# Re-ordering of the attention TensorE stream: shifted scores alternate row lanes, score units move, and the value product is issued in two column halves

A Trainium2 kernel in raw Bass, reviewed for correctness before it was run.

## The reference

~~~python
import numpy as np
import jax
import jax.numpy as jnp
def _softmax(x, axis=-1):
    return jax.nn.softmax(x, axis=axis)
def _gelu(x):
    return jax.nn.gelu(x, approximate=True)
def _silu(x):
    return jax.nn.silu(x)
def _sigmoid(x):
    return jax.nn.sigmoid(x)
def _layernorm(x, axis=-1, eps=1e-05):
    m = jnp.mean(x, axis=axis, keepdims=True)
    v = jnp.var(x, axis=axis, keepdims=True)
    return (x - m) / jnp.sqrt(v + eps)
def _scatter_add(tgt, idx, src, axis=0):
    return tgt.at[idx].add(src)
def _segment_sum(src, seg, n):
    return jax.ops.segment_sum(src, seg, n)
kernel_name = 'mk_decoder_postln_d1_seqx_r2_ede1ac'
def setup_inputs(seed: int=0):
    np.random.seed(seed)
    _w = jnp.asarray
    def _rec_inputs():
        import jax
        import jax.numpy as jnp
        _rk = jax.random.key(seed)
        x = -0.0003929 + 0.9999 * jax.random.normal(jax.random.fold_in(_rk, 1), (4, 1024, 512), jnp.float32)
        _lenS = 1024 - jax.random.randint(jax.random.fold_in(_rk, 7), (4,), 0, max(1, 1024 // 4) + 1, jnp.int32)
        _lenS2 = 2048 - jax.random.randint(jax.random.fold_in(_rk, 8), (4,), 0, max(1, 2048 // 4) + 1, jnp.int32)
        _ctx_1024P = jax.random.normal(jax.random.fold_in(_rk, 11), (4, 16, 512), jnp.float32)
        _ctx_1024c = jax.random.dirichlet(jax.random.fold_in(_rk, 511), 0.3 * jnp.ones((16,), jnp.float32), (4, 2048))
        _ctx_1024t = jnp.einsum('bsk,bkd->bsd', _ctx_1024c, _ctx_1024P)
        _ctx_1024t = _ctx_1024t * jax.lax.rsqrt(jnp.mean(jnp.square(_ctx_1024t)) + 1e-12) * 0.953939
        ctx_1024 = -1.52775e-05 + 0.999936 * (_ctx_1024t + 0.3 * jax.random.normal(jax.random.fold_in(_rk, 611), (4, 2048, 512), jnp.float32))
        fside_BxSx1_0 = -0.00265932 + 1.00408 * jax.random.normal(jax.random.fold_in(_rk, 12), (4, 1024, 1), jnp.float32)
        return (x, ctx_1024, fside_BxSx1_0)
    x, ctx_1024, fside_BxSx1_0 = _rec_inputs()
    def _L0_attn_setup():
        import jax, jax.numpy as jnp
        import numpy as np
        B, S, F, H = (2, 512, 512, 16)
        def _lin(x, w, b):
            return jnp.einsum('bsf,of->bso', x, w) + b
        key = jax.random.key(seed)
        ks = jax.random.split(key, 16)
        sc = 0.02
        d = {'x': jax.random.normal(ks[0], (B, S, F), jnp.float32)}
        names = ['wq', 'wk', 'wv', 'vq', 'vk', 'vv', 'wo']
        for i, n in enumerate(names):
            d[n + '_w'] = jax.random.normal(ks[1 + 2 * i], (F, F), jnp.float32) * sc
            d[n + '_b'] = jax.random.normal(ks[2 + 2 * i], (F,), jnp.float32) * sc
        return d
    _L0_attn_all = _L0_attn_setup()
    _L0_attn_in = {k: v for k, v in _L0_attn_all.items() if k in ('wq_w', 'wq_b', 'wk_w', 'wk_b', 'wv_w', 'wv_b', 'vq_w', 'vq_b', 'vk_w', 'vk_b', 'vv_w', 'vv_b', 'wo_w', 'wo_b')}
    del _L0_attn_all
    def _L0_xattn_setup():
        import jax, jax.numpy as jnp
        import numpy as np
        from jax import lax
        KERNEL_SIZE = 2
        DILATION = 1
        key = jax.random.key(seed)
        k1, k2, k3, k4, k5 = jax.random.split(key, 5)
        bsz, h_size, seq_len = (8, 512, 512)
        z1ss = jax.random.normal(k1, (bsz, 2 * h_size, seq_len), dtype=jnp.float32)
        uss = jax.random.normal(k2, (bsz, 4 * h_size, seq_len), dtype=jnp.float32)
        z0 = jax.random.normal(k3, (bsz, 2 * h_size, 1), dtype=jnp.float32)
        weight = 0.01 * jax.random.normal(k4, (4 * h_size, h_size, KERNEL_SIZE), dtype=jnp.float32)
        bias = 0.01 * jax.random.normal(k5, (4 * h_size,), dtype=jnp.float32)
        return {'z1ss': z1ss, 'uss': uss, 'z0': z0, 'weight': weight, 'bias': bias}
    _L0_xattn_all = _L0_xattn_setup()
    _L0_xattn_in = {k: v for k, v in _L0_xattn_all.items() if k in ('weight', 'bias')}
    del _L0_xattn_all
    def _L0_ffn_setup():
        import jax, jax.numpy as jnp
        import numpy as np
        B, S, D_IN, D_OUT = (16, 2048, 512, 512)
        ACT_BITS = 8
        QB = float(2 ** (ACT_BITS - 1) - 1)
        key = jax.random.key(seed)
        k1, k2, k3 = jax.random.split(key, 3)
        x = jax.random.normal(k1, (B, S, D_IN), dtype=jnp.float32)
        ternary_weight = jax.random.randint(k2, (D_OUT, D_IN), 0, 3, dtype=jnp.int32)
        bias = jax.random.normal(k3, (D_OUT,), dtype=jnp.float32)
        act_scale = (jnp.max(jnp.abs(x)) / QB).astype(jnp.float32)
        return {'x': x, 'ternary_weight': ternary_weight, 'bias': bias, 'act_scale': act_scale}
    _L0_ffn_all = _L0_ffn_setup()
    _L0_ffn_in = {k: v for k, v in _L0_ffn_all.items() if k in ('ternary_weight', 'bias', 'act_scale')}
    del _L0_ffn_all
    return {'x': x, 'ctx_1024': ctx_1024, 'fside_BxSx1_0': fside_BxSx1_0, 'L0_attn_wq_w': _L0_attn_in['wq_w'], 'L0_attn_wq_b': _L0_attn_in['wq_b'], 'L0_attn_wk_w': _L0_attn_in['wk_w'], 'L0_attn_wk_b': _L0_attn_in['wk_b'], 'L0_attn_wv_w': _L0_attn_in['wv_w'], 'L0_attn_wv_b': _L0_attn_in['wv_b'], 'L0_attn_vq_w': _L0_attn_in['vq_w'], 'L0_attn_vq_b': _L0_attn_in['vq_b'], 'L0_attn_vk_w': _L0_attn_in['vk_w'], 'L0_attn_vk_b': _L0_attn_in['vk_b'], 'L0_attn_vv_w': _L0_attn_in['vv_w'], 'L0_attn_vv_b': _L0_attn_in['vv_b'], 'L0_attn_wo_w': _L0_attn_in['wo_w'], 'L0_attn_wo_b': _L0_attn_in['wo_b'], 'L0_xattn_weight': _L0_xattn_in['weight'], 'L0_xattn_bias': _L0_xattn_in['bias'], 'L0_ffn_ternary_weight': _L0_ffn_in['ternary_weight'], 'L0_ffn_bias': _L0_ffn_in['bias'], 'L0_ffn_act_scale': _L0_ffn_in['act_scale']}
def reference(x, ctx_1024, fside_BxSx1_0, L0_attn_wq_w, L0_attn_wq_b, L0_attn_wk_w, L0_attn_wk_b, L0_attn_wv_w, L0_attn_wv_b, L0_attn_vq_w, L0_attn_vq_b, L0_attn_vk_w, L0_attn_vk_b, L0_attn_vv_w, L0_attn_vv_b, L0_attn_wo_w, L0_attn_wo_b, L0_xattn_weight, L0_xattn_bias, L0_ffn_ternary_weight, L0_ffn_bias, L0_ffn_act_scale):
    import jax
    import jax.numpy as jnp
    def _L0_attn_ref(x, wq_w, wq_b, wk_w, wk_b, wv_w, wv_b, vq_w, vq_b, vk_w, vk_b, vv_w, vv_b, wo_w, wo_b):
        import jax, jax.numpy as jnp
        import numpy as np
        B, S, F, H = (2, 512, 512, 16)
        def _lin(x, w, b):
            return jnp.einsum('bsf,of->bso', x, w) + b
        b, s, f = x.shape
        hc = f // H
        q = _lin(_lin(x, wq_w, wq_b), vq_w, vq_b)
        k = _lin(_lin(x, wk_w, wk_b), vk_w, vk_b)
        v = _lin(_lin(x, wv_w, wv_b), vv_w, vv_b)
        q = q.reshape(b, s, hc, H).transpose(2, 0, 1, 3)
        k = k.reshape(b, s, hc, H).transpose(2, 0, 1, 3)
        v = v.reshape(b, s, hc, H).transpose(2, 0, 1, 3)
        scale = jnp.sqrt(jnp.asarray(H, q.dtype))
        scores = jnp.einsum('cbqh,cbkh->cbqk', q, k) / scale
        attn = jax.nn.softmax(scores, axis=-1)
        o = jnp.einsum('cbqk,cbkh->cbqh', attn, v)
        o = o.reshape(H, b, s, hc).transpose(1, 2, 0, 3).reshape(b, s, f)
        return _lin(o, wo_w, wo_b)
    def _L0_xattn_ref(z1ss, uss, z0, weight, bias):
        import jax, jax.numpy as jnp
        import numpy as np
        from jax import lax
        KERNEL_SIZE = 2
        DILATION = 1
        h_size = z1ss.shape[1] // 2
        z1h, z1c = (z1ss[:, :h_size], z1ss[:, h_size:])
        z0h, z0c0 = (z0[:, :h_size], z0[:, h_size:])
        z0c = jnp.concatenate([z0c0, z1c], axis=2)[:, :, :-1]
        pad = (KERNEL_SIZE - 1) * DILATION
        b = z1h.shape[0]
        hid = jnp.broadcast_to(z0h, (b, h_size, pad))
        xp = jnp.concatenate([hid, z1h], axis=2)
        conv = lax.conv_general_dilated(xp, weight, window_strides=(1,), padding='VALID', rhs_dilation=(DILATION,), dimension_numbers=('NCH', 'OIH', 'NCH'))
        out = uss + conv + bias[None, :, None]
        it, ot, gt, ft = jnp.split(out, 4, axis=1)
        it, ot, gt, ft = (jax.nn.sigmoid(it), jax.nn.sigmoid(ot), jnp.tanh(gt), jax.nn.sigmoid(ft))
        ct = ft * z0c + it * gt
        ht = ot * jnp.tanh(ct)
        return jnp.concatenate([ht, ct], axis=1)
    def _L0_ffn_ref(x, ternary_weight, bias, act_scale):
        import jax, jax.numpy as jnp
        import numpy as np
        B, S, D_IN, D_OUT = (16, 2048, 512, 512)
        ACT_BITS = 8
        QB = float(2 ** (ACT_BITS - 1) - 1)
        scale = jnp.maximum(act_scale, 1e-05)
        x_int = jnp.clip(jnp.round(x / scale), -QB, QB)
        x_dq = jnp.nan_to_num(x_int * scale, nan=0.0, posinf=10000.0, neginf=-10000.0)
        w = ternary_weight.astype(jnp.float32) - 1.0
        return jnp.einsum('bsi,oi->bso', x_dq, w) + bias
    x = _layernorm(x + _L0_attn_ref(x, L0_attn_wq_w, L0_attn_wq_b, L0_attn_wk_w, L0_attn_wk_b, L0_attn_wv_w, L0_attn_wv_b, L0_attn_vq_w, L0_attn_vq_b, L0_attn_vk_w, L0_attn_vk_b, L0_attn_vv_w, L0_attn_vv_b, L0_attn_wo_w, L0_attn_wo_b), axis=-1)
    x = _layernorm(x + _L0_xattn_ref(x, ctx_1024, fside_BxSx1_0, L0_xattn_weight, L0_xattn_bias), axis=-1)
    x = _layernorm(x + _L0_ffn_ref(x, L0_ffn_ternary_weight, L0_ffn_bias, L0_ffn_act_scale), axis=-1)
    return x
_drawn_inputs = setup_inputs
def setup_inputs(seed=0):
    import zlib
    import numpy as np
    out = dict(_drawn_inputs(seed))
    spreads = {}
    factors = {'fside_BxSx1_0': 4.228,
     'L0_attn_wq_w': 8.0,
     'L0_attn_wq_b': 8.0,
     'L0_attn_wk_w': 8.0,
     'L0_attn_wk_b': 200.0,
     'L0_attn_wv_w': 6.848,
     'L0_attn_wv_b': 5.765,
     'L0_attn_vq_w': 8.0,
     'L0_attn_vq_b': 8.0,
     'L0_attn_vk_w': 8.0,
     'L0_attn_vk_b': 200.0,
     'L0_attn_vv_w': 5.189,
     'L0_attn_vv_b': 13.521,
     'L0_attn_wo_w': 3.566,
     'L0_xattn_bias': 21.478,
     'L0_attn_wo_b': 26.159}
    for name, (base, spread) in spreads.items():
        noise = np.random.default_rng([zlib.crc32(name.encode()), seed]).standard_normal(out[name].shape)
        drawn = base * np.exp(spread * noise) if base else spread * noise
        out[name] = jnp.asarray(drawn.astype(out[name].dtype))
    for name, factor in factors.items():
        out[name] = (out[name] * factor).astype(out[name].dtype)
    return out
~~~

## The kernel before

This version passed the check below.

Parts that the change does not touch are left out, as marked.

~~~python
from contextlib import ExitStack
import concourse.bass as bass
from concourse import mybir
from concourse.alu_op_type import AluOpType as ALU
ACT = mybir.ActivationFunctionType
AX_X = mybir.AxisListType.X
F32 = mybir.dt.float32
F32R = mybir.dt.float32r
BF16 = mybir.dt.bfloat16
I32 = mybir.dt.int32
P = 128
B, S, F = 4, 1024, 512
N = B * S
KC = F // P
HEADS, DH = 32, 16
HALF = S // 2
SCALE = 0.25
PARTS = 2
ROWS = 3 * DH
ROWS_SHIFT = ROWS + PARTS
LANE = 64
QT = S // P
VW = 2 * DH
SLOTS = 2 * HEADS
PAIRS = SLOTS // 2
EPS = 1e-5
ROUND = 1.5 * 2.0 ** 23
QB = 127.0
FINITE = 3.0e38
DMA = 16
def combine(nc, block, sem, mem, x, x_t, room, w_nat, v_t, b_cols, vb_cols, bv_cols, vvb_row, w_hi, w_lo, qk_bias, v_bias, comb_out, bias_out):
    BANKS = 6
    GROUPS = 3 * KC
    with ExitStack() as ctx:
        sb = lambda name, shape, dt: ctx.enter_context(nc.sbuf_tensor(name, shape, dt))
# ... lines 36 to 73 left out
        def _(pe):
# ... lines 75 to 77 left out
            def group(s, mt):
                if s * KC + mt >= BANKS:
                    pe.wait_ge(comb_out, s * KC + mt - BANKS + 1)
                for kc in range(KC):
                    mm = term(s, mt, kc)
                mm.then_inc(comb, 1)
            for kc in range(KC):
                pe.wait_ge(first_in[kc], 2 * DMA)
                for mt in range(KC):
                    mm = term(0, mt, kc)
                    if kc == KC - 1:
                        mm.then_inc(comb, 1)
            pe.wait_ge(w_in[1], 2 * KC * DMA)
            for mt in range(KC):
                group(1, mt)
            pe.wait_ge(wide_made, 3)
            for half in range(2):
                for j in range(4):
                    kc = j % 2 * 2 + half
                    mm = nc.tensor.matmul(bank[6][VW * j:VW * j + VW, :], b_wide[j // 2][:, kc, :], vt[j // 2][:, kc, :],
                                          start=(half == 0), stop=(half == 1))
            mm.then_inc(rows_full, 1)
            pe.wait_ge(w_in[2], 2 * KC * DMA)
            for kc in range(KC):
                mm = nc.tensor.matmul(bank[7], bv_wide[:, kc, :], vt[2][:, kc, :],
                                      start=(kc == 0), stop=(kc == KC - 1))
            mm.then_inc(v_bias_made, 1)
            for mt in range(2):
                group(2, mt)
            pe.wait_ge(rows_made, 5)
            for mt in range(KC):
                mm = nc.tensor.matmul(bank[6][:, 2 * mt:2 * mt + 2], rows[:, mt * P:(mt + 1) * P], pick[:],
                                      start=True, stop=True)
            mm.then_inc(bias_made, 1)
            for mt in range(2, KC):
                group(2, mt)
        @block.vector
        def _(dve):
# ... lines 116 to 125 left out
            for g in range(GROUPS):
# ... lines 127 to 139 left out
                if g == GROUPS - 3:
# ... lines 141 to 143 left out
                    for s in range(2):
                        nc.vector.tensor_tensor(qk_bias[:, s, :], by_s[:, s, :], vbc[s][:], ALU.add).then_inc(bias_out, 1)
def load_x_block(sp, x, x_t, i, first):
    sp.dma_start(x["raw"][i][:], x_t.rearrange("(c p) n -> p c n", p=P)[:, :, bass.ds(first, HALF)])\
        .then_inc(x["in"][i], DMA)
def split_x_block(nc, dve, x, i, n, landed):
# ... lines 150 to 152 left out
    nc.vector.tensor_tensor(x["lo"][i][:], x["raw"][i][:], x["hi"][i][:].bitcast(F32), ALU.subtract)\
        .then_inc(x["made"], 1)
def product3(nc, out, terms, first=True, last=True):
    n = 3 * len(terms)
    i = 0
# ... lines 158 to 162 left out
LEAD = 3 * QT
PROJECTED = N // HALF * 3 * KC
OPS = 12 * DMA
MAXES = 2 * PARTS * DMA
def load_op(sp, qk_scr, ops, i, s):
    q, k = [qk_scr[m, :, bass.ds(s * DH, DH), :] for m in range(2)]
    k = k.rearrange("a r (b l n) -> a r b l n", b=2, l=2)
    for lane in range(2):
        r0 = LANE * lane
        for r, (q_part, k_part) in enumerate(((0, 0), (0, 1), (1, 0))):
            rows = slice(r0 + r * DH, r0 + (r + 1) * DH)
            sp.dma_start(ops["q"][i][rows, :, :].bitcast(F32), q[q_part].rearrange("r (b n) -> r b n", b=2))\
                .then_inc(ops["in"][i], DMA)
            sp.dma_start(ops["k"][i][rows, :, :].bitcast(F32), k[k_part, :, :, lane, :]).then_inc(ops["in"][i], DMA)
def store_max(sp, ops, i, b):
    for lane in range(2):
        for part in range(PARTS):
            r = LANE * lane + ROWS + part
            sp.dma_start(ops["q"][i][r:r + 1, b, :].bitcast(F32),
                         ops["max_parts"][i % 2][b][:, part, :].bitcast(F32)).then_inc(ops["max_in"][i][b], DMA)
def score_lane(nc, mem, ops, i, b, t, lane):
    r = slice(LANE * lane, LANE * lane + ROWS)
    return nc.tensor.matmul(mem["pair"][t % 2][:, lane * HALF:(lane + 1) * HALF],
                            ops["q"][i][r, b, t:S:QT], ops["k"][i][r, b, :], start=True, stop=True)
def max_of_unit(nc, dve, mem, ops, b, t, n):
    dve.wait_ge(ops["s1_full"], n + 1)
    nc.vector.tensor_reduce(ops["max"][b][:, t:t + 1], mem["pair"][t % 2][:], AX_X, ALU.max,
                            negate=True).then_inc(ops["maxed"], 1)
def split_max(nc, pool, ops, i, b, n, units, stored=None):
    pool.wait_ge(ops["maxed"], units)
    if stored is not None:
        pool.wait_ge(ops["max_in"][(i - 2) % 4][b], stored)
    pool.sem_inc(ops["waited"], 1)
    m, out = ops["max"][b], ops["max_parts"][i % 2][b]
# ... lines 197 to 199 left out
def copy_values(nc, pool, ops, v_sb, s, i):
    values_of = v_sb[:].rearrange("p a f -> p (a f)").rearrange("p (s t d) -> p s t d", s=SLOTS, t=2 * QT)
    pool.sem_inc(ops["waited"], 1)
    nc.gpsimd.tensor_copy(ops["v"][i][:, :, 0:DH], values_of[:, bass.ds(s, 1), :, :]
                          .rearrange("p s t d -> p (s t) d")).then_inc(ops["v_ready"], 1)
def project(nc, block, sem, mem, x, x_t, w_hi, w_lo, qk_bias, v_bias, qk_scr, v_sb, ops, comb_out, bias_out, proj, qk_lo, v_out):
    BLK = N // HALF
    GROUPS = 3 * KC
    UNITS_FROM = BLK - LEAD // GROUPS
    BANKS = 4
    with ExitStack() as ctx:
        sb = lambda name, shape, dt: ctx.enter_context(nc.sbuf_tensor(name, shape, dt))
# ... lines 212 to 244 left out
        def _(pe):
            def blocks(it, units=False):
                for i in range(2):
# ... lines 248 to 250 left out
                    for j in range(GROUPS):
# ... lines 252 to 256 left out
                        for kc in range(KC):
# ... lines 258 to 261 left out
                            else:
                                m = slice((j - 2 * KC) * P, (j - 2 * KC + 1) * P)
                                terms.append((xh[i][:, kc, m], xl[i][:, kc, m], w_hi[2][:, kc, :], w_lo[2][:, kc, :]))
                        product3(nc, bank[j % BANKS], terms).then_inc(proj, 1)
                        if units and j % 2 == 1:
                            unit(i * GROUPS + j - 1)
                            unit(i * GROUPS + j)
            def unit(n):
                i, b, t = n // 16, n // QT % 2, n % QT
                if t == 0 and b == 0:
                    pe.wait_ge(ops["in"][i], OPS)
                if n >= 2:
                    pe.wait_ge(ops["maxed"], n - 1)
                score_lane(nc, mem, ops, i, b, t, 0)
                score_lane(nc, mem, ops, i, b, t, 1).then_inc(ops["s1_full"], 1)
            pe.wait_ge(comb_out, GROUPS)
            pe.wait_ge(bias_out, 3)
            with pe.Fori(0, BLK // 2 - 1) as it:
                blocks(it)
            blocks(BLK // 2 - 1, units=True)
        @block.scalar
        def _(act):
# ... lines 284 to 293 left out
        def _(dve):
# ... lines 295 to 302 left out
            for blk in range(BLK):
                i, beta = blk % 2, blk // (BLK // 2)
                for j in range(GROUPS):
                    if j < 2 * KC:
                        dve.wait_ge(qk_hi, blk * (2 * KC) + j + 1)
                        nc.vector.scalar_tensor_tensor(
                            out=parts[j % 4][:, 1, :], in0=bank[j % BANKS],
                            scalar=qk_bias[:, j // KC, j % KC:j % KC + 1],
                            in1=parts[j % 4][:, 0, :].bitcast(F32), op0=ALU.add, op1=ALU.subtract).then_inc(qk_lo, 1)
                    else:
                        tile = blk % (BLK // 2) * KC + j - 2 * KC
                        dve.wait_ge(proj, blk * GROUPS + j + 1)
# ... lines 315 to 317 left out
                    if blk >= UNITS_FROM and j % 2 == 1:
                        for n in range((blk - UNITS_FROM) * GROUPS + j - 1, (blk - UNITS_FROM) * GROUPS + j + 1):
                            if n == 16:
                                dve.wait_ge(ops["split"], 1)
                            max_of_unit(nc, dve, mem, ops, n // QT % 2, n % QT, n)
                if blk + 2 < BLK:
                    split_x_block(nc, dve, x, i, blk + 2, blk // 2 * DMA + 2 * DMA)
        @block.gpsimd
        def _(pool):
            for b in range(2):
                for i in range(4):
                    pool.sem_inc(ops["max_in"][i][b], DMA)
            pool.wait_ge(v_out, KC + BLK // 2 * KC)
            copy_values(nc, pool, ops, v_sb, 0, 0)
            for n in range(LEAD // QT - 1):
                split_max(nc, pool, ops, n // 2, n % 2, n, n * QT + QT)
def attend(nc, block, sem, mem, qk_scr, v_sb, us_scr, r_scr, on_scr, cw_scr, wo_t, conv_w, x_nat, wo_b, tern_t, norm, late, ops, proj, qk_lo, v_out):
    STEPS = QT
    TILES = 4
    RING = 3
    DEEP = 4
    WIDE_FROM = 2 * STEPS + 5
    with ExitStack() as ctx:
        sb = lambda name, shape, dt: ctx.enter_context(nc.sbuf_tensor(name, shape, dt))
        for i in range(2, 4):
            ops["q"].append(sb(f"q_op{i}", [P, 2, S], F32R))
            ops["k"].append(sb(f"k_op{i}", [P, 2, HALF], F32R))
        qop, kop = ops["q"], ops["k"]
        vop = ops["v"]
        probs = [sb(f"probs{i}", [P, TILES, HALF], F32) for i in range(DEEP)]
        u = norm["u"]
        taps = sb("conv_w_taps", [P, 2, KC * P], F32)
        both = sb("conv_w_both", [P, KC * P], F32)
        wide = sb("conv_w_parts", [P, 3, PARTS, KC * P], F32R)
        bank = mem["banks"]
        s2_bank = [bank[4], bank[5], bank[6]]
        wide_bank = s2_bank + [bank[0], bank[1], bank[2]]
        pv_bank = bank[7]
        op_in, max_in, ones = ops["in"], ops["max_in"], ops["ones"]
        s1_full, maxed, split = ops["s1_full"], ops["maxed"], ops["split"]
        v_ready = ops["v_ready"]
        s2_full = sem("s2_full")
        exp_done = sem("exp_done")
        pv_step = sem("pv_step")
        pv_out = sem("pv_out")
        waited = sem("waited")
        taps_in = sem("taps_in")
        taps_hi = sem("taps_hi")
        taps_lo = sem("taps_lo")
        both_made = sem("both_made")
        both_hi = sem("both_hi")
        wide_made = sem("wide_made")
        wide_out = late["cw_stored"]
        u_stored = norm["u_stored"]
        LAST = SLOTS // 4 - 1
        def load_taps(sp, w):
            sp.dma_start(taps[:], conv_w[bass.ds(w, 1), :, :, :].rearrange("a p (t c) n -> p (a t) (c n)", t=2))\
                .then_inc(taps_in, DMA)
        def score_bank(k, n, j, last):
            wide = (k * STEPS + n - WIDE_FROM) * TILES + j
            if last and wide >= 0:
                return wide_bank[wide % (2 * RING)]
            return s2_bank[(k * (STEPS * TILES) + n * TILES + j) % RING]
        @block.sync
        def _(sp):
            sp.wait_ge(proj, PROJECTED)
            sp.wait_ge(ones, 5)
            load_op(sp, qk_scr, ops, 2, 2)
            load_taps(sp, 0)
            def slot(it, k, first=False, last=False):
                s = it * 4 + k
                if first and k == 0:
                    sp.wait_ge(split, 3)
                    store_max(sp, ops, 1, 0)
                    sp.wait_ge(ones, 6)
                    load_op(sp, qk_scr, ops, 3, 3)
                elif not (last and k > 0):
                    sp.wait_ge(s2_full, s * (STEPS * TILES))
                    sp.sem_inc(waited, 1)
                    load_op(sp, qk_scr, ops, (k + 3) % 4, s + 3)
                if not (last and k == 3) and not (first and k == 0):
                    sp.wait_ge(split, s * 2 + 3)
                    store_max(sp, ops, (k + 1) % 4, 0)
                if k % 2 == 0 and not first:
                    store_parts(sp, norm, on_scr, it - 1, k // 2)
                if not (first and k == 0):
                    sp.wait_ge(pv_out, s + 1)
                    sp.sem_inc(waited, 1)
                    store_out(sp, norm, us_scr, s - 1, (k - 1) % 2)
                if k % 2 == 0 and not (first and k == 0):
                    load_pair(sp, norm, us_scr, it * 2 + (k - 2) // 2)
                if k % 2 == 1 and not (first and k == 1):
                    load_recips(sp, norm, r_scr, it * 2 + (k - 3) // 2)
                if not (last and k == 3):
                    sp.wait_ge(split, s * 2 + 4)
                    store_max(sp, ops, (k + 1) % 4, 1)
                if last and k < 2:
                    sp.wait_ge(norm["parts_stored"], PAIRS // 2 * PART_STORES + DMA)
                    for half in range(2):
                        load_o(sp, late, on_scr, 0, k, half)
                if last and k == 0:
                    sp.dma_start(late["tern_raw"][:], tern_t.rearrange("(c p) n -> p c n", p=P)).then_inc(late["tern_in"], DMA)
                if last and k == 1:
                    sp.dma_start(late["wo_raw"][:], wo_t.rearrange("(c p) n -> p c n", p=P)).then_inc(late["wo_in"], DMA)
                    sp.dma_start(late["wo_bias"][:], wo_b.broadcast_to([P, F])).then_inc(late["wo_bias_in"], DMA)
                if last and k == 2:
                    sp.wait_ge(v_ready, SLOTS)
                    for t in range(KC):
                        b, row = t // 2, t % 2 * P
                        sp.dma_start(late["x_first"][:, t, :], x_nat[b, row:row + P, :])\
                            .then_inc(late["x_in"], DMA)
                if k == 3:
                    sp.wait_ge(wide_made, it + 1)
                    sp.sem_inc(waited, 1)
                    sp.dma_start(cw_scr[bass.ds(it, 1), :, :].rearrange("a p n -> p (a n)"),
                                 wide[:].rearrange("p v a n -> p (v a n)").bitcast(F32)).then_inc(wide_out, DMA)
                    if not last:
                        load_taps(sp, it + 1)
            for k in range(4):
                slot(0, k, first=True)
            with sp.Fori(1, LAST) as it:
                for k in range(4):
                    slot(it, k)
            for k in range(4):
                slot(LAST, k, last=True)
            store_parts(sp, norm, on_scr, PAIRS // 2 - 1, 0)
            sp.wait_ge(pv_out, SLOTS + 1)
            store_out(sp, norm, us_scr, SLOTS - 1, 1)
        @block.tensor
        def _(pe):
            pe.wait_ge(ones, 4)
            pe.wait_ge(qk_lo, 8 + PROJECTED // 3 * 2)
            pe.wait_ge(v_out, 4 + PROJECTED // 3)
            def s2(i, n, j, last, ready):
                lane = (n + j) % 2
                r = slice(LANE * lane, LANE * lane + ROWS_SHIFT)
                wide = (i * STEPS + n - WIDE_FROM) * TILES + j
                if last and RING <= wide < 2 * RING:
                    pe.wait_ge(maxed, SLOTS * 2 * QT)
                elif last and wide >= 2 * RING:
                    pe.wait_ge(exp_done, ready - RING)
                else:
                    pe.wait_ge(exp_done, ready)
                nc.tensor.matmul(score_bank(i, n, j, last), kop[i][r, j // 2, n // 2 * P:(n // 2 + 1) * P],
                                 qop[i][r, j // 2, j % 2 * HALF:(j % 2 + 1) * HALF],
                                 start=True, stop=True).then_inc(s2_full, 1)
            def pv(s, k, n):
                pe.wait_ge(exp_done, s * (STEPS * TILES) + n * TILES + TILES + RING)
                for j in range(TILES):
                    kt = n // 2 + QT // 2 * ((n + j) % 2)
                    mm = nc.tensor.matmul(pv_bank[32 * j:32 * j + 32, :], vop[k % 2][:, j // 2 * QT + kt, :],
                                          probs[n % DEEP][:, j, :], start=(n == 0), stop=(n == STEPS - 1))
                mm.then_inc(pv_step, 1)
            def slot(it, k, first=False, last=False):
                s = it * 4 + k
                for n in range(STEPS):
                    for half in range(2):
                        unit = 2 * n + half
                        ahead = k + 1 if unit < QT else k + 2
                        for side in range(2):
                            j = 2 * half + side
                            cell = k * (STEPS * TILES) + n * TILES + j
                            ready = s * (STEPS * TILES) + n * TILES + j + (2 if cell < 2 else 1)
                            if side == 1 and not (last and ahead >= 4):
                                if unit == QT:
                                    pe.wait_ge(op_in[ahead % 4], (it + ahead // 4 + 1) * OPS)
                                pe.wait_ge(maxed, s * 16 + unit + LEAD - 1)
                                b, t = 1 - unit // QT, unit % QT
                                score_lane(nc, mem, ops, ahead % 4, b, t, (n + 1) % 2)
                                score_lane(nc, mem, ops, ahead % 4, b, t, n % 2).then_inc(s1_full, 1)
                            if n == 0 and j % 2 == 0:
                                pe.wait_ge(max_in[k][j // 2], (it + 1) * MAXES + DMA)
                            s2(k, n, j, last, ready)
                    if n == 1:
                        pe.wait_ge(v_ready, s + 1)
                        pe.wait_ge(pv_out, s + 1)
                    if n > 0:
                        pv(s, k, n - 1)
                    elif not (first and k == 0):
                        pv(s - 1, (k - 1) % 4, STEPS - 1)
            for k in range(4):
                slot(0, k, first=True)
            with pe.Fori(1, LAST) as it:
                for k in range(4):
                    slot(it, k)
            for k in range(4):
                slot(LAST, k, last=True)
            pv(LAST * 4 + 3, 3, STEPS - 1)
        @block.scalar
        def _(act):
            act.sem_inc(exp_done, RING)
            act.sem_inc(pv_step, DEEP)
            act.sem_inc(pv_out, 1)
            for i in range(2):
                act.sem_inc(u_stored[i], DMA)
            def evacuate(s, k, uses):
                act.wait_ge(pv_step, s * STEPS + STEPS + DEEP)
                act.wait_ge(u_stored[k % 2], uses * DMA + DMA)
                nc.scalar.copy(u[k % 2][:], pv_bank).then_inc(pv_out, 1)
            def slots(it, first=False, last=False):
                for k in range(4):
                    s = it * 4 + k
                    for n in range(STEPS):
                        act.wait_ge(pv_step, s * STEPS + n + 1)
                        for j in range(TILES):
                            act.wait_ge(s2_full, s * (STEPS * TILES) + n * TILES + j + 1)
                            nc.scalar.activation(probs[n % DEEP][:, j, :], score_bank(k, n, j, last), ACT.Exp,
                                                 scale=SCALE).then_inc(exp_done, 1)
                            if n == 1 and j == 0 and not (first and k == 0):
                                evacuate(s - 1, (k - 1) % 4, it * 2 + (k - 1) // 2)
            slots(0, first=True)
            with act.Fori(1, LAST) as it:
                slots(it)
            slots(LAST, last=True)
            evacuate(LAST * 4 + 3, 3, LAST * 2 + 1)
        @block.vector
        def _(dve):
            def slot(it, k, first=False, units=16):
                s = it * 4 + k
                for n in range(units):
                    if n % QT == 0:
                        dve.wait_ge(split, s * 2 + n // QT + 2)
                    if n == 2 and k % 2 == 1 and not (first and k == 1):
                        recips(dve, nc, norm, it * 2 + (k - 3) // 2)
                    max_of_unit(nc, dve, mem, ops, 1 - n // QT, n % QT, s * 16 + n + LEAD)
            for k in range(4):
                slot(0, k, first=True)
            with dve.Fori(1, LAST) as it:
                for k in range(4):
                    slot(it, k)
            slot(LAST, 0)
            slot(LAST, 1)
            slot(LAST, 2, units=QT)
            recips(dve, nc, norm, PAIRS - 2)
            dve.wait_ge(late["tern_in"], DMA)
            nc.vector.tensor_scalar(late["tern"][:], late["tern_raw"][:], -1.0, None, ALU.add)\
                .then_inc(late["tern_made"], 1)
            dve.wait_ge(late["wo_in"], DMA)
            dve.wait_ge(late["tern_made"], 1)
            nc.vector.tensor_copy(late["wo_hi"][:], late["wo_raw"][:]).then_inc(late["wo_hi_made"], 1)
            dve.wait_ge(late["wo_hi_made"], 1)
            nc.vector.tensor_tensor(late["wo_lo"][:], late["wo_raw"][:], late["wo_hi"][:].bitcast(F32), ALU.subtract)\
                .then_inc(late["wo_made"], 1)
        @block.gpsimd
        def _(pool):
            def tap_parts(w):
                pool.wait_ge(taps_in, w * DMA + DMA)
                pool.wait_ge(wide_out, w * DMA + DMA)
                pool.sem_inc(waited, 1)
                hi, lo = wide[:, 0:3:2, 0, :], wide[:, 0:3:2, 1, :]
                nc.gpsimd.tensor_copy(hi, taps[:]).then_inc(taps_hi, 1)
                pool.wait_ge(taps_hi, w + 1)
                nc.gpsimd.tensor_tensor(lo, taps[:], hi.bitcast(F32), ALU.subtract).then_inc(taps_lo, 1)
            def both_parts(w):
                hi, lo = wide[:, 1, 0, :], wide[:, 1, 1, :]
                nc.gpsimd.tensor_tensor(both[:], taps[:, 0, :], taps[:, 1, :], ALU.add).then_inc(both_made, 1)
                pool.wait_ge(both_made, w + 1)
# ... lines 575 to 580 left out
            for i in range(2, 4):
                nc.gpsimd.memset(kop[i][:].bitcast(F32), 1.0).then_inc(ones, 1)
            split_max(nc, pool, ops, 1, 0, 2, LEAD)
            pool.sem_inc(wide_out, DMA)
            pool.sem_inc(norm["parts_stored"], DMA)
            pool.sem_inc(norm["lo_made"], 1)
            def slot(it, k, first=False, last=False):
                s = it * 4 + k
                if not (last and k == 3):
                    pool.wait_ge(pv_step, s * STEPS + DEEP)
                    copy_values(nc, pool, ops, v_sb, s + 1, (k + 1) % 2)
                    use = None if first and k < 1 else (it + (k - 1) // 4) * MAXES + MAXES + DMA
                    split_max(nc, pool, ops, (k + 1) % 4, 1, s * 2 + 3, s * 16 + LEAD + QT, use)
                if k % 2 == 1 and not (first and k == 1):
                    normalise(pool, nc, norm, it * 2 + (k - 3) // 2)
                if k == 0:
                    tap_parts(it)
                if k == 2:
                    both_parts(it)
                if not (last and k >= 2):
                    split_max(nc, pool, ops, (k + 2) % 4, 0, s * 2 + 4, s * 16 + LEAD + 16, it * MAXES + MAXES + DMA)
            for k in range(4):
                slot(0, k, first=True)
            with pool.Fori(1, LAST) as it:
                for k in range(4):
                    slot(it, k)
            for k in range(4):
                slot(LAST, k, last=True)
        return pv_out
def store_out(sp, norm, us_scr, s, i):
    sp.dma_start(us_scr[bass.ds(s, 1), :, :].rearrange("s p n -> p (s n)"), norm["u"][i][:])\
# ... lines 612 to 622 left out
def load_recips(sp, norm, r_scr, t):
# ... lines 624 to 628 left out
    sp.sem_inc(norm["waited"], 1)
    sp.dma_start(norm["den"][:], rows.rearrange("a (o m) -> a o m", o=1).broadcast_to([8, DH, HALF]))\
        .then_inc(norm["o_in"], DMA)
PART_STORES = 4 * DMA
def store_parts(sp, norm, on_scr, two, half):
    sp.wait_ge(norm["lo_made"], two * 2 + half + 2)
    sp.sem_inc(norm["waited"], 1)
    for head in range(2):
        for bl in range(2):
            p0 = 64 * head + VW * bl
            row = (half * 2 + head) * VW
            sp.dma_start(on_scr[:, bass.ds(two, 1), bl, row:row + VW, :].rearrange("a o p n -> p (a o) n"),
                         norm["parts"][p0:p0 + VW, :, :].bitcast(F32)).then_inc(norm["parts_stored"], DMA)
# ... lines 642 to 644 left out
def normalise(pool, nc, norm, t):
# ... lines 646 to 652 left out
    nc.gpsimd.tensor_tensor(norm["parts"][:, 1, :], norm["o"][:], norm["parts"][:, 0, :].bitcast(F32), ALU.subtract)\
        .then_inc(norm["lo_made"], 1)
def load_o(sp, late, on_scr, p, n, half):
    b, bl = 2 * p + n % 2, n // 2
    cols = slice(half * (HALF // 2), (half + 1) * (HALF // 2))
    for part, dst in enumerate((late["o_hi"], late["o_lo"])):
        sp.dma_start(dst[:, n % 2 * KC:(n % 2 + 1) * KC, cols].bitcast(F32),
                     on_scr[part, b * KC:(b + 1) * KC, bl, :, cols].rearrange("c p n -> p c n"))\
            .then_inc(late["o_in"][n % 2][half], DMA)
class Steps:
    def __init__(self, engine, sem):
# ... lines 664 to 668 left out
def finish(nc, block, sem, attended, mem, us_scr, r_scr, on_scr, cw_scr, norm, late, x_nat, ctx_in, conv_b, z0, ffn_b, act_scale, out):
    TT = S // P
    HF = F // 2
    GATES = (0, 2, 3, 1)
    CONVS = 4 * KC
    TILES = 2 * TT
    RING = 4
    WO_BANKS = (4, 2, 3, 5, 0, 1)
    WO_TILES = ((0, 0), (0, 1), (1, 0), (1, 1), (0, 2), (1, 2), (0, 3), (1, 3)) + \
        tuple((bi, t) for bi in range(2) for t in range(KC, TT))
    ORDER = (tuple(range(TILES)), (0, 1, 2, 3, 4, 5, 8, 9, 6, 10, 11, 7, 12, 13, 14, 15))
    O_AT = ({}, {0: 11, 1: 12, 3: 13, 4: 14, 6: 15})
    R_AT = ({}, {0: 14, 1: 15})
    TURN_AT = ({}, {1: 12, 3: 13, 5: 14, 7: 15})
    FFN_AT = ({}, {0: 11, 3: 12, 4: 13, 6: 14, 8: 15})
    COPY_AT = ({}, {0: 13, 2: 14, 4: 15})
    O_SLOT = {s: s - 6 for s in range(6, CONVS - 3)}
    R_SLOT = {s: s - 4 for s in range(4, CONVS - 3)}
    LAST_BANKS = (7, 4, 5)
    GAP_O, GAP_R, GAP_LAST = {12: 7, 13: 8, 14: 10}, {12: (9, 10), 13: (11,), 15: (12,)}, {13: 9}
    X_AT = {2: 10, 3: 11, 4: 9, 6: 12, 7: 14, 8: 13, 10: 15}
# ... lines 690 to 722 left out
    with ExitStack() as ctx:
        sb = lambda name, shape, dt: ctx.enter_context(nc.sbuf_tensor(name, shape, dt))
# ... lines 725 to 796 left out
        def _(sp):
# ... lines 798 to 809 left out
            def store(p, q):
                bi, t = ffn_tile(q)
                sp.wait_ge(normed, place["ffn", p, q] + 1 + RING)
                sp.dma_start(out[2 * p + bi, t * P:(t + 1) * P, :], yo[q % 2][:]).then_inc(stored[q % 2], DMA)
            def next_o(p, n, half):
                sp.wait_ge(wo_full, p * TILES + (4 * n - 4 if n < 2 else ((2, 7), (4, 8))[n - 2][half]))
                load_o(sp, late, on_scr, p, n, half)
            def first_ctx(p):
# ... lines 818 to 906 left out
        def _(pool):
            G = nc.gpsimd
# ... lines 909 to 921 left out
            def add_wob(p, bi, t):
                pool.wait_ge(x_in[bi * TT + t], (p if (bi, t) in WO_TILES[:KC] else p + 1) * DMA)
                G.tensor_tensor(x_at(bi, t), x_at(bi, t), wob[:], ALU.add).then_inc(x_wob, 1)
            def add_wob_first(i):
# ... lines 926 to 935 left out
            def last_term(p, w):
                bi, c = wo_tile(w)
                pool.wait_ge(normed, place["wo", p, w] + 1 + RING)
                if c >= 2:
                    pool.wait_ge(wx_made, 2 * p * KC + WO_TILES.index((bi, c - 2)) + 1)
# ... lines 941 to 1000 left out
        def _(act):
            A = nc.scalar
# ... lines 1003 to 1023 left out
            def high_parts(p, w):
                bi, c = wo_tile(w)
                n = 2 * p * KC + w
                if p == 1:
                    act.wait_ge(conv_full, CONVS)
                act.wait_ge(normed, place["wo", p, w] + 1 + RING)
                act.wait_ge(pad_made, p + 1)
                A.copy(wx[1][0][:, c, bi, :], x1[:, bi, c, 1:F + 1:2]).then_inc(wx_hi, 1)
# ... lines 1032 to 1099 left out
        def _(pe):
            def turn(p, q):
# ... lines 1102 to 1105 left out
                for kc in range(KC):
                    mm = nc.tensor.transpose(bank[6].bitcast(BF16)[:, kc * P:(kc + 1) * P],
                                             xi[q % 2][:, kc * P:(kc + 1) * P], ident[:])
                mm.then_inc(tp_full, 1)
            def ffn(p, q):
                n = p * TILES + q
# ... lines 1112 to 1118 left out
                for kc in range(KC):
                    mm = nc.tensor.matmul(ffn_bank(p, q), xit[q % 2][:, kc, :], wt[:, kc, :],
                                          start=(kc == 0), stop=(kc == KC - 1))
                mm.then_inc(ffn_full, 1)
            def wo_stage(p):
                for pos in range(TILES):
# ... lines 1125 to 1133 left out
                    elif p == 1:
                        pe.wait_ge(gate_in, CONVS - 1 if WO_BANKS[pos] in (0, 1, 4) else CONVS)
                    cols = slice(t % KC * P, (t % KC + 1) * P)
                    product3(nc, bank[WO_BANKS[pos % 6]], [
                        (oh[:, bi * KC + kc, cols], ol[:, bi * KC + kc, cols], woh[:, kc, :], wol[:, kc, :])
                        for kc in range(KC)]).then_inc(wo_full, 1)
            def conv_block(p, s, c):
# ... lines 1141 to 1149 left out
                if c == KC - 1:
                    mm.then_inc(conv_full, 1)
            def convs(p):
                for s in range(CONVS):
# ... lines 1154 to 1183 left out
        def _(dve):
            V = nc.vector
# ... lines 1186 to 1193 left out
            def rounded(p, q):
                n = p * TILES + q
                bi, t = ffn_tile(q)
                dve.wait_ge(normed, x2_place(p, q) + 1 + RING)
                if n >= 2:
                    dve.wait_ge(xi_made, n - 1)
                steps.done(V.tensor_scalar(yq[q % 2][:], x_at(bi, t), sc[:, 2:3], QB, ALU.mult, ALU.min))
                V.tensor_scalar(yq[q % 2][:], yq[q % 2][:], -QB, ROUND, ALU.max, ALU.add).then_inc(y_round, 1)
            def out_of_wo(p, pos):
                bi, t = wo_tile(pos)
                def source(dst):
                    dve.wait_ge(wo_full, p * TILES + pos + 1)
                    dve.wait_ge(x_wob, added[p, ffn_of(bi, t) if p else pos] + 1)
                    x = xw[:, pos, :] if p == 0 and pos < KC else x_at(bi, t)
                    V.tensor_tensor(dst, bank[WO_BANKS[pos % 6]], x, ALU.add).then_inc(wo_out, 1)
# ... lines 1209 to 1219 left out
            def first_term(p, w):
                bi, c = wo_tile(w)
                dve.wait_ge(normed, place["wo", p, w] + 1 + RING)
                dve.wait_ge(pad_made, p + 1)
                if c >= 2:
# ... lines 1225 to 1265 left out
            def convs(p):
                for s in range(CONVS):
# ... lines 1268 to 1287 left out
                    if g == 2:
                        dve.wait_ge(gate_out, p * CONVS + s + 1)
                        V.tensor_tensor(gin[:, 0, :, :], gin[:, 0, :, :], gin[:, 1, :, :], ALU.mult)
                        dve.wait_ge(normed, place["wo", p, WO_TILES.index((1, KC + m))] + 1 + RING)
                        steps.done(V.tensor_tensor(gin[:, 2, :, :], gin[:, 2, :, :], x1[:, :, KC + m, 0:F], ALU.mult))
                        V.tensor_tensor(gin[:, 0, :, :], gin[:, 0, :, :], gin[:, 2, :, :], ALU.add).then_inc(cell_made, 1)
# ... lines 1294 to 1318 left out
_INS = ["x", "x_t", "wq", "wk", "wv", "vq_t", "vk_t", "vv_t", "wq_b", "wk_b", "wv_b", "vq_b", "vk_b", "vv_b",
        "wo_t", "wo_b", "conv_w", "conv_b", "z0", "ctx", "tern_t", "ffn_b", "act_scale"]
def build(nc, a, out):
    scr = lambda name, shape, dt: nc.dram_tensor(name, shape, dt, kind="Internal").ap()
# ... lines 1323 to 1327 left out
    with ExitStack() as ctx:
        pair = [ctx.enter_context(nc.psum_tensor(f"psum{i}", [P, 2 * HALF], F32)) for i in range(4)]
# ... lines 1330 to 1334 left out
        with nc.sbuf_tensor("values", [P, N // P, F], F32) as v_sb, ExitStack() as early:
            first_ops = (nc.sbuf_base + 31) // 32 * 32
            sb = lambda name, shape, dt: early.enter_context(nc.sbuf_tensor(name, shape, dt))
            sem = lambda name: early.enter_context(nc.semaphore(name))
# ... lines 1339 to 1358 left out
            with ExitStack() as weights:
                sb = lambda name, shape, dt: weights.enter_context(nc.sbuf_tensor(name, shape, dt))
# ... lines 1361 to 1377 left out
            with ExitStack() as keep:
                sb = lambda name, shape, dt: keep.enter_context(nc.sbuf_tensor(name, shape, dt))
                sem = lambda name: keep.enter_context(nc.semaphore(name))
# ... lines 1381 to 1398 left out
                late = {
# ... lines 1400 to 1409 left out
                    "wo_bias": keep.enter_context(nc.sbuf_tensor("wo_bias", [P, F], F32)),
                    "tern": keep.enter_context(nc.sbuf_tensor("tern", [P, KC, F], BF16)),
# ... lines 1412 to 1425 left out
def kernel(**inputs):
# ... lines 1427 to 1430 left out
    L = "L0_attn_"
# ... lines 1432 to 1452 left out
    for name in _INS:
        v = np.ascontiguousarray(arrays[name])
        given[f"in_{name}_dram"] = v
        aps[name] = nc.dram_tensor(f"in_{name}_dram", v.shape, mybir.dt.from_np(v.dtype), kind="ExternalInput").ap()
    out = nc.dram_tensor("out_0_dram", (B, S, F), F32, kind="ExternalOutput").ap()
# ... lines 1458 to 1461 left out
~~~

## The change

The attention loop on TensorE is re-sequenced two steps at a time, so that shifted scores are issued with row lanes 0 and 1 strictly alternating and the score units for later slots are interleaved between them. The product with the values is split into two 256-column halves, so that half of it can fill the gap between neighbouring score matmuls. The exponential follows the new cell order by writing tile `c ^ n % 2`. The aim is denser TensorE work with the same arithmetic and the same semaphore totals.

~~~diff
--- before.py
+++ after.py
@@ -372,13 +372,14 @@
         LAST = SLOTS // 4 - 1
         def load_taps(sp, w):
             sp.dma_start(taps[:], conv_w[bass.ds(w, 1), :, :, :].rearrange("a p (t c) n -> p (a t) (c n)", t=2))\
                 .then_inc(taps_in, DMA)
-        def score_bank(k, n, j, last):
-            wide = (k * STEPS + n - WIDE_FROM) * TILES + j
+        def score_bank(k, t, last):
+            cell = k * (STEPS * TILES) + t
+            wide = cell - WIDE_FROM * TILES
             if last and wide >= 0:
                 return wide_bank[wide % (2 * RING)]
-            return s2_bank[(k * (STEPS * TILES) + n * TILES + j) % RING]
+            return s2_bank[cell % RING]
         @block.sync
         def _(sp):
             sp.wait_ge(proj, PROJECTED)
             sp.wait_ge(ones, 5)
@@ -447,63 +448,84 @@
         def _(pe):
             pe.wait_ge(ones, 4)
             pe.wait_ge(qk_lo, 8 + PROJECTED // 3 * 2)
             pe.wait_ge(v_out, 4 + PROJECTED // 3)
-            def s2(i, n, j, last, ready):
-                lane = (n + j) % 2
-                r = slice(LANE * lane, LANE * lane + ROWS_SHIFT)
-                wide = (i * STEPS + n - WIDE_FROM) * TILES + j
+            def shifted(it, k, t, last):
+                n, c = t // TILES, t % TILES
+                j = c ^ n % 2
+                r = slice(LANE * (t % 2), LANE * (t % 2) + ROWS_SHIFT)
+                cell = k * (STEPS * TILES) + t
+                wide = cell - WIDE_FROM * TILES
+                if n == 0 and c % 2 == 0:
+                    pe.wait_ge(max_in[k][j // 2], (it + 1) * MAXES + DMA)
                 if last and RING <= wide < 2 * RING:
                     pe.wait_ge(maxed, SLOTS * 2 * QT)
                 elif last and wide >= 2 * RING:
-                    pe.wait_ge(exp_done, ready - RING)
+                    pe.wait_ge(exp_done, it * 4 * (STEPS * TILES) + cell + 1 - RING)
                 else:
-                    pe.wait_ge(exp_done, ready)
-                nc.tensor.matmul(score_bank(i, n, j, last), kop[i][r, j // 2, n // 2 * P:(n // 2 + 1) * P],
-                                 qop[i][r, j // 2, j % 2 * HALF:(j % 2 + 1) * HALF],
+                    pe.wait_ge(exp_done, it * 4 * (STEPS * TILES) + cell + (2 if cell < 2 else 1))
+                nc.tensor.matmul(score_bank(k, t, last), kop[k][r, j // 2, n // 2 * P:(n // 2 + 1) * P],
+                                 qop[k][r, j // 2, j % 2 * HALF:(j % 2 + 1) * HALF],
                                  start=True, stop=True).then_inc(s2_full, 1)
-            def pv(s, k, n):
-                pe.wait_ge(exp_done, s * (STEPS * TILES) + n * TILES + TILES + RING)
+            def unit(it, k, u, lane, last):
+                s = it * 4 + k
+                ahead = k + 1 if u < QT else k + 2
+                if last and ahead >= 4:
+                    return
+                if u == QT:
+                    pe.wait_ge(op_in[ahead % 4], (it + ahead // 4 + 1) * OPS)
+                pe.wait_ge(maxed, s * 16 + u + LEAD - 1)
+                b, t = 1 - u // QT, u % QT
+                score_lane(nc, mem, ops, ahead % 4, b, t, lane)
+                score_lane(nc, mem, ops, ahead % 4, b, t, 1 - lane).then_inc(s1_full, 1)
+            def values(s, k, n, half):
+                if n == 0 and half == 0:
+                    pe.wait_ge(v_ready, s + 1)
+                    pe.wait_ge(pv_out, s + 1)
+                if half == 0:
+                    pe.wait_ge(exp_done, s * (STEPS * TILES) + n * TILES + TILES + RING)
+                cols = slice(half * (HALF // 2), (half + 1) * (HALF // 2))
                 for j in range(TILES):
                     kt = n // 2 + QT // 2 * ((n + j) % 2)
-                    mm = nc.tensor.matmul(pv_bank[32 * j:32 * j + 32, :], vop[k % 2][:, j // 2 * QT + kt, :],
-                                          probs[n % DEEP][:, j, :], start=(n == 0), stop=(n == STEPS - 1))
-                mm.then_inc(pv_step, 1)
+                    mm = nc.tensor.matmul(pv_bank[32 * j:32 * j + 32, cols], vop[k % 2][:, j // 2 * QT + kt, :],
+                                          probs[n % DEEP][:, j, cols], start=(n == 0 and half == 0),
+                                          stop=(n == STEPS - 1), skip_group_check=True)
+                if half == 1:
+                    mm.then_inc(pv_step, 1)
             def slot(it, k, first=False, last=False):
                 s = it * 4 + k
-                for n in range(STEPS):
-                    for half in range(2):
-                        unit = 2 * n + half
-                        ahead = k + 1 if unit < QT else k + 2
-                        for side in range(2):
-                            j = 2 * half + side
-                            cell = k * (STEPS * TILES) + n * TILES + j
-                            ready = s * (STEPS * TILES) + n * TILES + j + (2 if cell < 2 else 1)
-                            if side == 1 and not (last and ahead >= 4):
-                                if unit == QT:
-                                    pe.wait_ge(op_in[ahead % 4], (it + ahead // 4 + 1) * OPS)
-                                pe.wait_ge(maxed, s * 16 + unit + LEAD - 1)
-                                b, t = 1 - unit // QT, unit % QT
-                                score_lane(nc, mem, ops, ahead % 4, b, t, (n + 1) % 2)
-                                score_lane(nc, mem, ops, ahead % 4, b, t, n % 2).then_inc(s1_full, 1)
-                            if n == 0 and j % 2 == 0:
-                                pe.wait_ge(max_in[k][j // 2], (it + 1) * MAXES + DMA)
-                            s2(k, n, j, last, ready)
-                    if n == 1:
-                        pe.wait_ge(v_ready, s + 1)
-                        pe.wait_ge(pv_out, s + 1)
+                def values_before(n, half):
                     if n > 0:
-                        pv(s, k, n - 1)
+                        values(s, k, n - 1, half)
                     elif not (first and k == 0):
-                        pv(s - 1, (k - 1) % 4, STEPS - 1)
+                        values(s - 1, (k - 1) % 4, STEPS - 1, half)
+                for n in range(0, STEPS, 2):
+                    t, u = n * TILES, 2 * n
+                    shifted(it, k, t, last)
+                    shifted(it, k, t + 1, last)
+                    unit(it, k, u, 0, last)
+                    shifted(it, k, t + 2, last)
+                    values_before(n, 0)
+                    unit(it, k, u + 1, 0, last)
+                    shifted(it, k, t + 3, last)
+                    shifted(it, k, t + 4, last)
+                    values_before(n, 1)
+                    unit(it, k, u + 2, 0, last)
+                    shifted(it, k, t + 5, last)
+                    shifted(it, k, t + 6, last)
+                    shifted(it, k, t + 7, last)
+                    unit(it, k, u + 3, 0, last)
+                    values(s, k, n, 0)
+                    values(s, k, n, 1)
             for k in range(4):
                 slot(0, k, first=True)
             with pe.Fori(1, LAST) as it:
                 for k in range(4):
                     slot(it, k)
             for k in range(4):
                 slot(LAST, k, last=True)
-            pv(LAST * 4 + 3, 3, STEPS - 1)
+            for half in range(2):
+                values(LAST * 4 + 3, 3, STEPS - 1, half)
         @block.scalar
         def _(act):
             act.sem_inc(exp_done, RING)
             act.sem_inc(pv_step, DEEP)
@@ -518,13 +540,14 @@
                 for k in range(4):
                     s = it * 4 + k
                     for n in range(STEPS):
                         act.wait_ge(pv_step, s * STEPS + n + 1)
-                        for j in range(TILES):
-                            act.wait_ge(s2_full, s * (STEPS * TILES) + n * TILES + j + 1)
-                            nc.scalar.activation(probs[n % DEEP][:, j, :], score_bank(k, n, j, last), ACT.Exp,
+                        for c in range(TILES):
+                            t = n * TILES + c
+                            act.wait_ge(s2_full, s * (STEPS * TILES) + t + 1)
+                            nc.scalar.activation(probs[n % DEEP][:, c ^ n % 2, :], score_bank(k, t, last), ACT.Exp,
                                                  scale=SCALE).then_inc(exp_done, 1)
-                            if n == 1 and j == 0 and not (first and k == 0):
+                            if t == TILES and not (first and k == 0):
                                 evacuate(s - 1, (k - 1) % 4, it * 2 + (k - 1) // 2)
             slots(0, first=True)
             with act.Fori(1, LAST) as it:
                 slots(it)
~~~

## The check

The check is the build for the chip, then a run in the instruction-level simulator with its race detector on. The run must end, and the outputs must be finite and agree with the reference within bounds. The ways it can end:

A. it passes
B. a data race: two accesses to the same memory (SBUF, PSUM or DRAM) that nothing orders, a PSUM bank conflict among them
C. a semaphore race: a wait that different increments can meet, or an increment or clear that is not ordered with a wait and can change what the wait sees
D. deadlock or hang: instructions wait on each other for ever, whether the build finds the cycle, the simulator stops, or the run times out
E. NaN or inf turns up in an output or on the way
F. wrong values: finite, but they differ from the reference by more than the check allows
G. a read of memory that was never written or still holds another tile's data, or an access out of bounds
H. the build refuses the kernel: no space, an operand or instruction that the hardware rules do not allow, or a check of the builder such as low-precision accumulation
I. the chip stops the program with an error

## The review, before the run

Constants: STEPS 8, TILES 4, RING 3, DEEP 4, 32 cells per slot, 128 per trip.

**Value bank (`pv_bank`, bank 7). This place deserves the least trust.** Two column halves now share one bank, and only `start=(n == 0 and half == 0)` opens the sum. The Trainium skill's PSUM page says a starting matmul clears the written bits of the whole 2 KiB bank over the quadrants it writes. A later matmul without the flag overwrites where the bit is clear.
- Each j writes exactly one quadrant, `32 * j:32 * j + 32`. Half 0 at n=0 clears all 512 columns of quadrant j and writes 0:256.
- Half 1 then finds clear bits in 256:512 and overwrites. Steps 1 to 7 add in both halves.
- A start on half 1 as well would have cleared half 0's bits; the code avoids that.
- `stop` on half 0 before half 1's last matmul changes no bits. `skip_group_check=True` covers the unusual group shape. The remaining risk is the builder or simulator modelling this differently.

**Order and count of value steps.** Each slot issues step 7 of the previous slot, then steps 0 to 6, in order. The tail `values(LAST * 4 + 3, 3, STEPS - 1, half)` closes the last one. `pv_step` rises once per step, after half 1, so a probs buffer is released only when both halves have read it. Half 1 has no wait of its own, but it follows half 0's `exp_done` wait on the same engine.

**Evacuation.** ScalarE evacuates slot s-1 at `t == TILES`, waiting for `pv_step` of s*8+4, which is half 1 of step 7.
- TensorE issues that half right after `shifted(t + 4)`, and no wait lies between them. `shifted(t + 4)` needs only the exponential of t+1, so there is no cycle.
- `shifted(t + 7)` needs the exponential of t+4, which ScalarE does before `evacuate`.
- Step 0 of slot s waits `pv_out` s+1 before it writes the bank. The initial 1 plus s evacuations gives s+1.

**Score ring (banks 4 to 6).** The threshold `it*128 + cell + 1` equals the old value.
- 128 mod 3 is 2, so cells 0 and 1 of a trip reuse a bank from two cells back; the `2 if cell < 2` covers them.
- In the last trip `wide` starts at cell 84. Cells 87 to 89 take banks 0 to 2 after `maxed` reaches 1024. The last unit is u=7 of k=2, number 62*16+7+24 = 1023, issued after cell 79, so the wait can be met.
- From wide 6, g-2 counts the exponential of g-6 plus the preset 3.

**Lane and tile mapping.** With `j = c ^ n % 2`, (n+j)%2 equals c%2, which equals t%2. So the row slice matches the `kt` formula in `values`. `%` binds tighter than `^`, so ScalarE writes the same j. `j // 2` is unchanged, so the two `max_in` waits at n=0 (c=0 and c=2) still cover batches 0 and 1.

**Units.** `maxed >= s*16+u+LEAD-1` frees the pair used two units earlier. Lanes 0 and 1 write different banks, and `s1_full` sits on the second matmul. All 16 units per slot appear once, in order. The `ahead >= 4` return matches the old condition, and `op_in` is still awaited at u=8.

**Operand reuse.** SyncE reloads operand (k+3)%4 after `s2_full` reaches s*32, so every shifted score of slot s-1 is done. Unit 15 now follows cell 31, but it reads operand s+1, not the one being reloaded.

**Other waits.** ScalarE at step G needs value steps through G-4. TensorE has issued through G-2 before step G when n is even, and at least through G-3 when it is odd. `v_ready` s+1 comes from GpSimd's slot s-1, which needs only the value steps of slot s-2. Unit 1 needs the maximum of slot s-1's unit 15, which depends on nothing later in the stream. No cycle found.

**Numerics and memory.** The terms and the accumulation order per element are unchanged. There are no new buffers, and every column of bank 7 is written before evacuation.

Chances: A 88%, B 2%, C 1%, D 3%, E 1%, F 2%, G 1%, H 2%, I 0%.

Forecast: A

## The result

The version passed the check. It also gave the right result on a Trainium2 chip.

## Why

The check passed and the chip gave the right result. No run with a part left out is shown, so the slips below are traced from the code and were not run.

**One open sum over two column halves of bank 7.** The line is `start=(n == 0 and half == 0)`. Each `j` writes `pv_bank[32 * j:32 * j + 32, cols]`, which is exactly one 32-partition quadrant. By the PSUM page of the Trainium skill, a starting matmul clears the written bits of the whole bank over that quadrant. Half 1 of step 0 therefore finds clear bits in columns 256 to 511 and overwrites the old slot's sum. Steps 1 to 7 add in both halves.

- With `start=(n == 0)` on both halves, half 1's start would clear half 0's bits. Step 1 would then overwrite columns 0 to 255, and step 0's share there would be lost. Not run.
- With half 1 issued before half 0 at step 0, half 0's start would clear the bits that half 1 had just set. Step 1 would then overwrite columns 256 to 511, and step 0's share there would be lost. Not run.

**Release of the bank and of the probabilities.** `if half == 1:` guards `mm.then_inc(pv_step, 1)`, so the count rises once per step and only after the last column half. ScalarE reuses a probs buffer, and evacuates, on that count. An increment on half 0 instead would let the evacuation read columns that half 1 was still to write. Not run.

**Step 0 against the evacuation.** `pe.wait_ge(pv_out, s + 1)` moved into `values` under `n == 0 and half == 0`. The preset 1 plus s evacuations gives s + 1. The `exp_done` wait beside it asks for cells 0 to 3 of the slot. ScalarE finishes those before it evacuates, so that wait could not have stood in for this one.

**No cycle around the evacuation.** In TensorE's code order for the first pair of a slot come `shifted(it, k, t + 4, last)`, then `values_before(n, 1)`, then cells 5 to 7, then step 0. ScalarE's order is the exponential of cell 4, the evacuation, then the exponential of cell 5. The evacuation waits for half 1, which TensorE issues with no wait after cell 4. Cells 5 to 7 need exponentials 2 to 4, all ahead of the evacuation. Step 0 waits for the evacuation itself through `pv_out`, and cell 8 is the first cell to need exponential 5; both come after half 1 in code order. Had half 1 been placed after step 0 or after cell 8, each engine would have waited on the other. Not run.

**Cell order on both sides.** TensorE computes `j = c ^ n % 2` and ScalarE writes `probs[n % DEEP][:, c ^ n % 2, :]`. Both call `score_bank(k, t, last)`. Since (n + j) % 2 equals t % 2, the lane agrees with `kt` in `values`. A plain `c` on the ScalarE side would have swapped tiles within each pair at odd steps and paired probabilities with the wrong query half and the wrong value tile. Not run.

**Score ring.** The thresholds keep their old values. 128 cells modulo 3 leaves 2, which `(2 if cell < 2 else 1)` covers. In the last trip cell 87 waits for 1024 maxima. The last unit, number 1023, follows cell 79, so the wait can be met.

The evidence does not settle whether `skip_group_check=True` was needed for the build, nor whether the new order is faster.

## On a chip

A simulator pass leaves open the real timing of engines that meet in one PSUM bank and the chip's own handling of the written bits; the PSUM page of the Trainium skill says a mistake with those bits gives wrong numbers and no error. Here a run on a Trainium2 chip also gave the right result, which agrees with the one-start scheme in the code. How often it was run there, and under what timing, is not shown.

## The review in hindsight

The forecast was right. The step that decided it was the value bank: "Half 1 then finds clear bits in 256:512 and overwrites", joined to the note that a start on half 1 too would have cleared half 0's bits. The evacuation order and the lane mapping closed the next two risks.

One step was looser than its wording. "which needs only the value steps of slot s-2" leaves out GpSimd's program order. Before `copy_values` in slot s-1, GpSimd must finish slot s-2, whose last `split_max` waits for `s * 16 + LEAD + 16` maxima, that is for unit 15 of that slot. The change moved this unit behind cell 31, so it deserved a line. It is still issued before TensorE enters slot s-1, so the conclusion stands. The path from `maxed` through `split` and SyncE's `store_max` to `max_in` was not traced for a cycle either.

## What to carry to other kernels

When one accumulation is split into column pieces that are open at the same time in one PSUM bank and quadrant, check that no matmul after the first one issued there carries the start flag while another piece still has terms to add, because a start clears the bits of the whole bank over that quadrant. The release count must not rise before the last piece is done, and the wait that protects the bank must stand before the first. When a TensorE stream is re-ordered, lay the other engine's order beside it and find the first instruction that needs something behind the other engine's wait. When a tile order changes, check that producer and consumer use the same index for the bank and for the destination.
